# DLRM tower: all eight small tables made hot, first-tile feature transposes moved to their own PSUM bank, pack fill moved earlier among the turn fills, start-up reordered with an early ScalarE activation

A Trainium2 kernel in raw Bass, reviewed for correctness before it was run.

## The reference

~~~python
import numpy as np
import jax
import jax.numpy as jnp
def _softmax(x, axis=-1):
    return jax.nn.softmax(x, axis=axis)
def _gelu(x):
    return jax.nn.gelu(x, approximate=True)
def _silu(x):
    return jax.nn.silu(x)
def _sigmoid(x):
    return jax.nn.sigmoid(x)
def _layernorm(x, axis=-1, eps=1e-05):
    m = jnp.mean(x, axis=axis, keepdims=True)
    v = jnp.var(x, axis=axis, keepdims=True)
    return (x - m) / jnp.sqrt(v + eps)
def _scatter_add(tgt, idx, src, axis=0):
    return tgt.at[idx].add(src)
def _segment_sum(src, seg, n):
    return jax.ops.segment_sum(src, seg, n)
kernel_name = 'mk_dlrm_tower_d1_rec_r8_cfaab7'
def setup_inputs(seed: int=0):
    np.random.seed(seed)
    _w = jnp.asarray
    def _rec_inputs():
        import jax
        import jax.numpy as jnp
        _tk = jax.random.key(seed)
        ids = jnp.stack([jax.random.randint(jax.random.fold_in(_tk, 200 + f), (512,), 0, v, jnp.int32) for f, v in enumerate([1250, 12500, 1000, 1250, 125000, 1250, 1000, 1250, 12500, 1250, 1250, 1000, 1000, 1250, 12500, 12500, 1000, 12500, 12500, 12500, 12500, 1000, 1000, 1250, 1250, 1000, 1250])], axis=1)
        tbl_0 = 0.05 * jax.random.normal(jax.random.fold_in(_tk, 500 + 0), (1250, 128), jnp.float32)
        tbl_1 = 0.05 * jax.random.normal(jax.random.fold_in(_tk, 500 + 1), (12500, 128), jnp.float32)
        tbl_2 = 0.05 * jax.random.normal(jax.random.fold_in(_tk, 500 + 2), (1000, 128), jnp.float32)
        tbl_3 = 0.05 * jax.random.normal(jax.random.fold_in(_tk, 500 + 3), (1250, 128), jnp.float32)
        tbl_4 = 0.05 * jax.random.normal(jax.random.fold_in(_tk, 500 + 4), (125000, 128), jnp.float32)
        tbl_5 = 0.05 * jax.random.normal(jax.random.fold_in(_tk, 500 + 5), (1250, 128), jnp.float32)
        tbl_6 = 0.05 * jax.random.normal(jax.random.fold_in(_tk, 500 + 6), (1000, 128), jnp.float32)
        tbl_7 = 0.05 * jax.random.normal(jax.random.fold_in(_tk, 500 + 7), (1250, 128), jnp.float32)
        tbl_8 = 0.05 * jax.random.normal(jax.random.fold_in(_tk, 500 + 8), (12500, 128), jnp.float32)
        tbl_9 = 0.05 * jax.random.normal(jax.random.fold_in(_tk, 500 + 9), (1250, 128), jnp.float32)
        tbl_10 = 0.05 * jax.random.normal(jax.random.fold_in(_tk, 500 + 10), (1250, 128), jnp.float32)
        tbl_11 = 0.05 * jax.random.normal(jax.random.fold_in(_tk, 500 + 11), (1000, 128), jnp.float32)
        tbl_12 = 0.05 * jax.random.normal(jax.random.fold_in(_tk, 500 + 12), (1000, 128), jnp.float32)
        tbl_13 = 0.05 * jax.random.normal(jax.random.fold_in(_tk, 500 + 13), (1250, 128), jnp.float32)
        tbl_14 = 0.05 * jax.random.normal(jax.random.fold_in(_tk, 500 + 14), (12500, 128), jnp.float32)
        tbl_15 = 0.05 * jax.random.normal(jax.random.fold_in(_tk, 500 + 15), (12500, 128), jnp.float32)
        tbl_16 = 0.05 * jax.random.normal(jax.random.fold_in(_tk, 500 + 16), (1000, 128), jnp.float32)
        tbl_17 = 0.05 * jax.random.normal(jax.random.fold_in(_tk, 500 + 17), (12500, 128), jnp.float32)
        tbl_18 = 0.05 * jax.random.normal(jax.random.fold_in(_tk, 500 + 18), (12500, 128), jnp.float32)
        tbl_19 = 0.05 * jax.random.normal(jax.random.fold_in(_tk, 500 + 19), (12500, 128), jnp.float32)
        tbl_20 = 0.05 * jax.random.normal(jax.random.fold_in(_tk, 500 + 20), (12500, 128), jnp.float32)
        tbl_21 = 0.05 * jax.random.normal(jax.random.fold_in(_tk, 500 + 21), (1000, 128), jnp.float32)
        tbl_22 = 0.05 * jax.random.normal(jax.random.fold_in(_tk, 500 + 22), (1000, 128), jnp.float32)
        tbl_23 = 0.05 * jax.random.normal(jax.random.fold_in(_tk, 500 + 23), (1250, 128), jnp.float32)
        tbl_24 = 0.05 * jax.random.normal(jax.random.fold_in(_tk, 500 + 24), (1250, 128), jnp.float32)
        tbl_25 = 0.05 * jax.random.normal(jax.random.fold_in(_tk, 500 + 25), (1000, 128), jnp.float32)
        tbl_26 = 0.05 * jax.random.normal(jax.random.fold_in(_tk, 500 + 26), (1250, 128), jnp.float32)
        _rk = jax.random.fold_in(_tk, 7)
        r_bottom_mlp_out = 4.13588e-05 + 0.999923 * jax.random.normal(jax.random.fold_in(_rk, 101), (512, 128), jnp.float32)
        W_top1 = 0.0405887 * jax.random.normal(jax.random.fold_in(_tk, 801), (607, 512), jnp.float32)
        W_top2 = 0.0441942 * jax.random.normal(jax.random.fold_in(_tk, 802), (512, 256), jnp.float32)
        W_top3 = 0.0625 * jax.random.normal(jax.random.fold_in(_tk, 803), (256, 1), jnp.float32)
        b_top1 = jnp.zeros((512,), jnp.float32)
        b_top2 = jnp.zeros((256,), jnp.float32)
        return (r_bottom_mlp_out, ids, tbl_0, tbl_1, tbl_2, tbl_3, tbl_4, tbl_5, tbl_6, tbl_7, tbl_8, tbl_9, tbl_10, tbl_11, tbl_12, tbl_13, tbl_14, tbl_15, tbl_16, tbl_17, tbl_18, tbl_19, tbl_20, tbl_21, tbl_22, tbl_23, tbl_24, tbl_25, tbl_26, W_top1, b_top1, W_top2, b_top2, W_top3)
    r_bottom_mlp_out, ids, tbl_0, tbl_1, tbl_2, tbl_3, tbl_4, tbl_5, tbl_6, tbl_7, tbl_8, tbl_9, tbl_10, tbl_11, tbl_12, tbl_13, tbl_14, tbl_15, tbl_16, tbl_17, tbl_18, tbl_19, tbl_20, tbl_21, tbl_22, tbl_23, tbl_24, tbl_25, tbl_26, W_top1, b_top1, W_top2, b_top2, W_top3 = _rec_inputs()
    def _L0_rec_setup():
        import jax, jax.numpy as jnp
        import numpy as np
        NUM_FEATURES = 27
        def _tril_indices(F):
            idx = []
            for i in range(F):
                for j in range(i):
                    idx.append(i * F + j)
            return np.asarray(idx, dtype=np.int32)
        TRIL_IDX = _tril_indices(NUM_FEATURES)
        key = jax.random.key(seed)
        k1, k2 = jax.random.split(key)
        B, F, D = (8192, NUM_FEATURES, 128)
        features = jax.random.normal(k1, (B, F, D), dtype=jnp.float32)
        bottom_mlp_out = jax.random.normal(k2, (B, D), dtype=jnp.float32)
        return {'features': features, 'bottom_mlp_out': bottom_mlp_out}
    _L0_rec_all = _L0_rec_setup()
    _L0_rec_in = {k: v for k, v in _L0_rec_all.items() if k in ()}
    del _L0_rec_all
    return {'r_bottom_mlp_out': r_bottom_mlp_out, 'ids': ids, 'tbl_0': tbl_0, 'tbl_1': tbl_1, 'tbl_2': tbl_2, 'tbl_3': tbl_3, 'tbl_4': tbl_4, 'tbl_5': tbl_5, 'tbl_6': tbl_6, 'tbl_7': tbl_7, 'tbl_8': tbl_8, 'tbl_9': tbl_9, 'tbl_10': tbl_10, 'tbl_11': tbl_11, 'tbl_12': tbl_12, 'tbl_13': tbl_13, 'tbl_14': tbl_14, 'tbl_15': tbl_15, 'tbl_16': tbl_16, 'tbl_17': tbl_17, 'tbl_18': tbl_18, 'tbl_19': tbl_19, 'tbl_20': tbl_20, 'tbl_21': tbl_21, 'tbl_22': tbl_22, 'tbl_23': tbl_23, 'tbl_24': tbl_24, 'tbl_25': tbl_25, 'tbl_26': tbl_26, 'W_top1': W_top1, 'b_top1': b_top1, 'W_top2': W_top2, 'b_top2': b_top2, 'W_top3': W_top3}
def reference(r_bottom_mlp_out, ids, tbl_0, tbl_1, tbl_2, tbl_3, tbl_4, tbl_5, tbl_6, tbl_7, tbl_8, tbl_9, tbl_10, tbl_11, tbl_12, tbl_13, tbl_14, tbl_15, tbl_16, tbl_17, tbl_18, tbl_19, tbl_20, tbl_21, tbl_22, tbl_23, tbl_24, tbl_25, tbl_26, W_top1, b_top1, W_top2, b_top2, W_top3):
    import jax
    import jax.numpy as jnp
    def _L0_rec_ref(features, bottom_mlp_out):
        import jax, jax.numpy as jnp
        import numpy as np
        NUM_FEATURES = 27
        def _tril_indices(F):
            idx = []
            for i in range(F):
                for j in range(i):
                    idx.append(i * F + j)
            return np.asarray(idx, dtype=np.int32)
        TRIL_IDX = _tril_indices(NUM_FEATURES)
        B = features.shape[0]
        F = features.shape[1]
        interactions = jnp.einsum('bfd,bgd->bfg', features, features)
        interactions = interactions.reshape(B, F * F)
        x = interactions[:, TRIL_IDX]
        return jnp.concatenate([bottom_mlp_out, x], axis=1)
    e = jnp.stack([tbl_0[ids[:, 0]], tbl_1[ids[:, 1]], tbl_2[ids[:, 2]], tbl_3[ids[:, 3]], tbl_4[ids[:, 4]], tbl_5[ids[:, 5]], tbl_6[ids[:, 6]], tbl_7[ids[:, 7]], tbl_8[ids[:, 8]], tbl_9[ids[:, 9]], tbl_10[ids[:, 10]], tbl_11[ids[:, 11]], tbl_12[ids[:, 12]], tbl_13[ids[:, 13]], tbl_14[ids[:, 14]], tbl_15[ids[:, 15]], tbl_16[ids[:, 16]], tbl_17[ids[:, 17]], tbl_18[ids[:, 18]], tbl_19[ids[:, 19]], tbl_20[ids[:, 20]], tbl_21[ids[:, 21]], tbl_22[ids[:, 22]], tbl_23[ids[:, 23]], tbl_24[ids[:, 24]], tbl_25[ids[:, 25]], tbl_26[ids[:, 26]]], axis=1)
    z = _L0_rec_ref(e, r_bottom_mlp_out)
    z = z.reshape(z.shape[0], -1)
    h = jnp.concatenate([z, r_bottom_mlp_out], axis=1)
    h = jnp.maximum(h @ W_top1 + b_top1, 0.0)
    h = jnp.maximum(h @ W_top2 + b_top2, 0.0)
    y = h @ W_top3
    return y
_drawn_inputs = setup_inputs
def setup_inputs(seed=0):
    import zlib
    import numpy as np
    out = dict(_drawn_inputs(seed))
    spreads = {'b_top1': (0.0, 0.1), 'b_top2': (0.0, 0.1)}
    factors = {'tbl_0': 4.636,
     'tbl_1': 5.155,
     'tbl_2': 4.693,
     'tbl_3': 4.034,
     'tbl_4': 4.92,
     'tbl_5': 4.232,
     'tbl_6': 4.568,
     'tbl_7': 4.024,
     'tbl_8': 4.672,
     'tbl_9': 5.051,
     'tbl_10': 4.381,
     'tbl_11': 4.426,
     'tbl_12': 4.664,
     'tbl_13': 4.373,
     'tbl_14': 5.005,
     'tbl_15': 4.818,
     'tbl_16': 4.81,
     'tbl_17': 5.366,
     'tbl_18': 4.16,
     'tbl_19': 4.139,
     'tbl_20': 4.148,
     'tbl_21': 5.054,
     'tbl_22': 4.934,
     'tbl_23': 4.78,
     'tbl_24': 4.363,
     'tbl_25': 5.126,
     'tbl_26': 4.566}
    for name, (base, spread) in spreads.items():
        noise = np.random.default_rng([zlib.crc32(name.encode()), seed]).standard_normal(out[name].shape)
        drawn = base * np.exp(spread * noise) if base else spread * noise
        out[name] = jnp.asarray(drawn.astype(out[name].dtype))
    for name, factor in factors.items():
        out[name] = (out[name] * factor).astype(out[name].dtype)
    return out
~~~

## The kernel before

This version passed the check below.

~~~python
from contextlib import ExitStack
import concourse.bass as bass
from concourse import mybir
F = 27
D = 128
B = 512
FP = 32
QUADS = 128 // FP
CHUNKS = -(-F // QUADS)
PAIRS = F * (F - 1) // 2
G = F - 1
N1, N2 = 512, 256
NT1, NT2 = N1 // 128, N2 // 128
TILES = [128, 128, 128, 128]
VOCAB = [1250, 12500, 1000, 1250, 125000, 1250, 1000, 1250, 12500, 1250, 1250, 1000, 1000, 1250,
         12500, 12500, 1000, 12500, 12500, 12500, 12500, 1000, 1000, 1250, 1250, 1000, 1250]
HOT_CHUNKS = 8
HOT_TABLES = [f for f in range(F) if VOCAB[f] <= 128 * HOT_CHUNKS][:7]
COLD_TABLES = [f for f in range(F) if f not in HOT_TABLES]
HOT, COLD = len(HOT_TABLES), len(COLD_TABLES)
FEATURES = COLD_TABLES + HOT_TABLES
RAWS = 4
PACKS = [[0, 5, 6], [1, 4], [2, 3]]
PACKED = [[(f, g) for c in cs for g in range(4 * c, min(4 * c + 4, F - 1)) for f in range(g + 1, F)] for cs in PACKS]
assert sorted(p for ps in PACKED for p in ps) == [(f, g) for f in range(F) for g in range(f)]
assert max(map(len, PACKED)) < 128
ONES_ROW = len(PACKED[0])
SPAN = 8
BATCH = SPAN * QUADS
TRG = 4
TRS = -(-COLD // TRG)
MAXT = max(TILES)
START = [("hot", 0)]
for _i in range(1, HOT):
    START.append(("hot", _i))
    if _i - 1 < TRS:
        START.append(("turn", _i - 1))
START += [("turn", _j) for _j in range(HOT - 1, TRS)]
def hot_fill(i):
    return START.index(("hot", i))
def turn_fill(t, j):
    return START.index(("turn", j)) if t == 0 else len(START) + (TRS + 1) * (t - 1) + j
def pack_fill(t):
    return len(START) + (TRS + 1) * t + (TRS if t + 1 < len(TILES) else 0)
def copier(u):
    return 1 if u < len(START) else u % 2
def build(nc, bottom, ids, hot_ids, hot_offsets, hot_tables, cold_tables, packing, w1p, w1b, w2, b2, w3, out):
    fp32, fp32r, i32 = mybir.dt.float32, mybir.dt.float32r, mybir.dt.int32
    ALU = mybir.AluOpType
    ACT = mybir.ActivationFunctionType
    starts = [sum(TILES[:t]) for t in range(len(TILES))]
    batches = [n // BATCH for n in TILES]
    first_batch = [sum(batches[:t]) for t in range(len(TILES))]
    with ExitStack() as ctx:
        def sb(name, shape, dt=fp32):
            return ctx.enter_context(nc.sbuf_tensor(name, shape, dt))
        def ps(name, shape):
            return ctx.enter_context(nc.psum_tensor(name, shape, fp32))
        def sem(name):
            return ctx.enter_context(nc.semaphore(name))
        ids_sb = sb("ids_sb", [128, len(TILES), COLD], i32)
        hot_ids_sb = sb("hot_ids_sb", [128, HOT, B], i32)
        hot_offsets_sb = sb("hot_offsets_sb", [128, 2])
        shifted = sb("shifted", [128, 2, 2, B])
        raw = sb("raw", [128, RAWS, HOT_CHUNKS, D])
        upper = sb("upper", [128, 2, HOT_CHUNKS, D], fp32r)
        lower = sb("lower", [128, 2, HOT_CHUNKS, D], fp32r)
        onehot = sb("onehot", [128, HOT_CHUNKS, B], fp32r)
        gathered_sb = sb("gathered_sb", [128, 2, COLD, D])
        turned = sb("turned", [D, B, FP])
        pairs = sb("pairs", [128, CHUNKS, MAXT])
        bottom_sb = sb("bottom_sb", [128, B // 128, D])
        bottom_t = sb("bottom_t", [D, B])
        ident = sb("ident", [128, 128])
        packing_sb = sb("packing_sb", [128, CHUNKS, 128])
        packed = sb("packed", [128, len(PACKS), MAXT])
        w1p_sb = sb("w1p_sb", [128, len(PACKS), N1])
        w1b_sb = sb("w1b_sb", [D, 2, N1])
        w1s = sb("w1s", [D, N1])
        w2_sb = sb("w2_sb", [128, NT1, N2])
        b2_sb = sb("b2_sb", [128, NT2])
        w3_sb = sb("w3_sb", [128, NT2])
        h1 = sb("h1", [128, NT1, MAXT])
        h2 = sb("h2", [128, NT2, MAXT])
        y_sb = sb("y_sb", [1, B])
        feat_ps = ps("feat_ps", [128, 2, TRG, 128])
        prod_ps = ps("prod_ps", [128, 2, SPAN, 128])
        h1_ps = ps("h1_ps", [128, 512])
        h2_ps = ps("h2_ps", [128, 512])
        ids_loaded = sem("ids_loaded")
        hot_ids_loaded = [sem(f"hot_ids_loaded_{i}") for i in range(HOT)]
        hot_offsets_loaded = sem("hot_offsets_loaded")
        shifted_made = sem("shifted_made")
        packing_loaded = sem("packing_loaded")
        raw_loaded = [sem(f"raw_loaded_{r}") for r in range(RAWS)]
        upper_made = sem("upper_made")
        lower_made = sem("lower_made")
        onehot_made = sem("onehot_made")
        onehot_used = sem("onehot_used")
        bottom_loaded = sem("bottom_loaded")
        w1p_loaded = sem("w1p_loaded")
        w1b_loaded = sem("w1b_loaded")
        w2_loaded = sem("w2_loaded")
        small_loaded = sem("small_loaded")
        gathered = [[sem(f"gathered_{p}_{j}") for j in range(TRS)] for p in range(2)]
        ident_zeroed = sem("ident_zeroed")
        ident_made = sem("ident_made")
        pads_set = sem("pads_set")
        bottom_turned = sem("bottom_turned")
        bottom_copied = sem("bottom_copied")
        w1s_made = sem("w1s_made")
        feat_ready = sem("feat_ready")
        feat_copied = [sem("feat_copied_0"), sem("feat_copied_1")]
        prod_ready = sem("prod_ready")
        prod_copied = [sem("prod_copied_dve"), sem("prod_copied_act")]
        h1_summed = sem("h1_summed")
        h1_ready = sem("h1_ready")
        h2_summed = sem("h2_summed")
        h2_ready = sem("h2_ready")
        y_summed = sem("y_summed")
        y_ready = sem("y_ready")
        out_stored = sem("out_stored")
        block = ctx.enter_context(nc.Block())
        def group(j):
            return range(TRG * j, min(TRG * j + TRG, COLD))
        @block.sync
        def _(sp):
            sp.dma_start(ids_sb[:, :, :], ids.rearrange("(t p) f -> p t f", p=128)).then_inc(ids_loaded, 16)
            for i in range(HOT):
                sp.dma_start(hot_ids_sb[:, i, :], hot_ids[i].partition_broadcast(128)).then_inc(hot_ids_loaded[i], 16)
                if i >= RAWS:
                    sp.wait_ge(lower_made, i - RAWS + 1)
                sp.dma_start(raw[:, i % RAWS, :, :], hot_tables[i]).then_inc(raw_loaded[i % RAWS], 16)
            sp.dma_start(packing_sb[:, :, :], packing).then_inc(packing_loaded, 16)
            sp.dma_start(w1p_sb[:, :, :], w1p).then_inc(w1p_loaded, 16)
            sp.wait_ge(y_ready, len(TILES))
            sp.dma_start(out.rearrange("b o -> o b"), y_sb[:, :]).then_inc(out_stored, 16)
            sp.wait_ge(out_stored, 16)
        @block.gpsimd
        def _(pool):
            nc.gpsimd.memset(ident[:, :], 0.0).then_inc(ident_zeroed, 1)
            pool.wait_ge(ident_zeroed, 1)
            nc.gpsimd.affine_select(out=ident[:, :], in_=ident[:, :], compare_op=ALU.not_equal, fill=1.0,
                                    base=0, pattern=[[-1, 128]], channel_multiplier=1).then_inc(ident_made, 1)
            pool.wait_ge(ids_loaded, 16)
            for t, n in enumerate(TILES):
                for j in range(TRS):
                    if t >= 2:
                        pool.wait_ge(feat_ready, turn_fill(t - 2, j) + 1)
                    for f in group(j):
                        nc.gpsimd.indirect_dma_start(
                            out=gathered_sb[0:n, t % 2, f, :], out_offset=None, in_=cold_tables[f],
                            in_offset=bass.IndirectOffsetOnAxis(ap=ids_sb[0:n, t, f:f + 1], axis=0),
                        ).then_inc(gathered[t % 2][j], 16)
        def copy_turned(eng, copy, side, t, j):
            u, fs, n = turn_fill(t, j), group(j), TILES[t]
            if copier(u) == side:
                eng.wait_ge(feat_ready, u + 1)
                copy(turned[:, starts[t]:starts[t] + n, fs[0]:fs[-1] + 1].rearrange("p b f -> p f b"),
                     feat_ps[:, u % 2, 0:len(fs), 0:n]).then_inc(feat_copied[u % 2], 1)
        def copy_blocks(eng, copy, side, t, k):
            m = first_batch[t] + k
            eng.wait_ge(prod_ready, m + 1)
            for q in (2 * side, 2 * side + 1):
                for s in range(QUADS):
                    cs = len(range(s, G, QUADS))
                    src = prod_ps[FP * q:FP * (q + 1), m % 2, :, G * q + s:G * (q + 1):QUADS]
                    dst = pairs[FP * s:FP * (s + 1), 0:cs, BATCH * k + q:BATCH * (k + 1):QUADS]
                    last = copy(dst.rearrange("p c b -> p b c"), src)
            last.then_inc(prod_copied[side], 1)
        def turns_after(t, k):
            if t + 1 == len(TILES):
                return range(0)
            return range(k, k + 1 if k < batches[t] - 1 else TRS)
        def copy_packed(eng, copy, side, t):
            u = pack_fill(t)
            if copier(u) == side:
                eng.wait_ge(feat_ready, u + 1)
                copy(packed[:, :, 0:TILES[t]],
                     feat_ps[:, u % 2, 0:len(PACKS), 0:TILES[t]]).then_inc(feat_copied[u % 2], 1)
        @block.vector
        def _(dve):
            def make_lower(i):
                dve.wait_ge(upper_made, i + 1)
                nc.vector.tensor_tensor(lower[:, i % 2, :, :], raw[:, i % RAWS, :, :],
                                        upper[:, i % 2, :, :].bitcast(fp32), ALU.subtract).then_inc(lower_made, 1)
            def make_onehot(i):
                dve.wait_ge(shifted_made, i + 1)
                for c in range(0, HOT_CHUNKS, 2):
                    if i >= 1:
                        if c < HOT_CHUNKS - 2:
                            dve.wait_ge(onehot_used, (HOT_CHUNKS // 2 - 1) * (i - 1) + c // 2 + 1)
                        else:
                            dve.wait_ge(feat_ready, hot_fill(i - 1) + 1)
                    nc.vector.tensor_scalar(onehot[:, c:c + 2, :], shifted[:, i % 2, :, :], float(c), None,
                                            ALU.is_equal).then_inc(onehot_made, 1)
            nc.vector.memset(turned[:, :, F:FP], 0.0).then_inc(pads_set, 1)
            nc.vector.memset(pairs[FP * (G % QUADS):128, CHUNKS - 1, :], 1.0).then_inc(pads_set, 1)
            make_onehot(0)
            for i in range(HOT):
                make_lower(i)
                if i >= 1:
                    make_onehot(i)
            dve.wait_ge(w1b_loaded, 16)
            nc.vector.tensor_tensor(w1s[:, :], w1b_sb[:, 0, :], w1b_sb[:, 1, :], ALU.add).then_inc(w1s_made, 1)
            def copy_y(t):
                dve.wait_ge(y_summed, t + 1)
                nc.vector.tensor_copy(y_sb[0:1, starts[t]:starts[t] + TILES[t]],
                                      h2_ps[0:1, 256:256 + TILES[t]]).then_inc(y_ready, 1)
            for t, n in enumerate(TILES):
                for k in range(batches[t]):
                    copy_blocks(dve, nc.vector.tensor_copy, 0, t, k)
                    for j in turns_after(t, k):
                        copy_turned(dve, nc.vector.tensor_copy, 0, t + 1, j)
                copy_packed(dve, nc.vector.tensor_copy, 0, t)
                dve.wait_ge(h1_summed, t + 1)
                nc.vector.tensor_scalar(h1[:, :, 0:n], h1_ps[:, :].rearrange("p (a b) -> p a b", a=NT1)[:, :, 0:n],
                                        0.0, None, ALU.max).then_inc(h1_ready, 1)
                if t >= 1:
                    copy_y(t - 1)
            copy_y(len(TILES) - 1)
        @block.scalar
        def _(act):
            act.dma_start(hot_offsets_sb[:, :], hot_offsets).then_inc(hot_offsets_loaded, 16)
            act.dma_start(bottom_sb[:, :, :], bottom.rearrange("(c p) d -> p c d", p=128)).then_inc(bottom_loaded, 16)
            act.dma_start(b2_sb[:, :], b2.rearrange("(m p) -> p m", p=128), allow_slow_non_contiguous=True).then_inc(small_loaded, 16)
            act.dma_start(w3_sb[:, :], w3.rearrange("(m p) o -> p (m o)", p=128), allow_slow_non_contiguous=True).then_inc(small_loaded, 16)
            def copy(dst, src):
                return nc.scalar.activation(dst, src, ACT.Copy)
            def make_upper(i):
                act.wait_ge(raw_loaded[i % RAWS], 16 * (i // RAWS + 1))
                if i >= 2:
                    act.wait_ge(feat_ready, hot_fill(i - 2) + 1)
                copy(upper[:, i % 2, :, :], raw[:, i % RAWS, :, :]).then_inc(upper_made, 1)
            def make_shifted(i):
                act.wait_ge(hot_ids_loaded[i], 16)
                if i >= 2:
                    act.wait_ge(onehot_made, HOT_CHUNKS // 2 * (i - 1))
                for e in range(2):
                    last = nc.scalar.activation(shifted[:, i % 2, e, :], hot_ids_sb[:, i, :], ACT.Identity,
                                                bias=hot_offsets_sb[:, e:e + 1])
                last.then_inc(shifted_made, 1)
            act.wait_ge(hot_offsets_loaded, 16)
            make_shifted(0)
            make_upper(0)
            act.wait_ge(bottom_turned, 1)
            copy(bottom_t[:, :], h1_ps[:, :]).then_inc(bottom_copied, 1)
            make_shifted(1)
            make_upper(1)
            act.dma_start(w1b_sb[:, :, :], w1b).then_inc(w1b_loaded, 16)
            act.dma_start(w2_sb[:, :, :], w2.rearrange("(k p) n -> p k n", p=128)).then_inc(w2_loaded, 16)
            for u, (kind, i) in enumerate(START):
                if kind == "hot" and i + 2 < HOT:
                    make_shifted(i + 2)
                act.wait_ge(feat_ready, u + 1)
                if kind == "hot":
                    copy(turned[:, :, COLD + i], feat_ps[:, u % 2, :, :]).then_inc(feat_copied[u % 2], 1)
                    if i + 2 < HOT:
                        make_upper(i + 2)
                else:
                    fs, n = group(i), TILES[0]
                    copy(turned[:, 0:n, fs[0]:fs[-1] + 1].rearrange("p b f -> p f b"),
                         feat_ps[:, u % 2, 0:len(fs), 0:n]).then_inc(feat_copied[u % 2], 1)
            def layer_2(t):
                act.wait_ge(h2_summed, t + 1)
                for m in range(NT2):
                    nc.scalar.activation(h2[:, m, 0:TILES[t]], h2_ps[:, 128 * m:128 * m + TILES[t]], ACT.Relu,
                                         bias=b2_sb[:, m:m + 1]).then_inc(h2_ready, 1)
            act.wait_ge(small_loaded, 32)
            for t in range(len(TILES)):
                for k in range(batches[t]):
                    copy_blocks(act, copy, 1, t, k)
                    for j in turns_after(t, k):
                        copy_turned(act, copy, 1, t + 1, j)
                if t >= 1:
                    layer_2(t - 1)
                copy_packed(act, copy, 1, t)
            layer_2(len(TILES) - 1)
        @block.tensor
        def _(pe):
            def wait_bank(u):
                if u >= 2:
                    pe.wait_ge(feat_copied[u % 2], u // 2)
            def turn(t, j):
                u, n = turn_fill(t, j), TILES[t]
                pe.wait_ge(gathered[t % 2][j], 16 * len(group(j)) * (t // 2 + 1))
                wait_bank(u)
                for i, f in enumerate(group(j)):
                    last = nc.tensor.transpose(feat_ps[:, u % 2, i, 0:n], gathered_sb[0:n, t % 2, f, :],
                                               ident[0:n, 0:n])
                last.then_inc(feat_ready, 1)
            def pick(i):
                u = hot_fill(i)
                pe.wait_ge(upper_made, i + 1)
                pe.wait_ge(lower_made, i + 1)
                wait_bank(u)
                acc = feat_ps[:, u % 2, :, :]
                for c in range(HOT_CHUNKS):
                    if c % 2 == 0:
                        pe.wait_ge(onehot_made, HOT_CHUNKS // 2 * i + c // 2 + 1)
                    nc.tensor.matmul(acc, upper[:, i % 2, c, :], onehot[:, c, :], start=(c == 0), stop=False)
                    last = nc.tensor.matmul(acc, lower[:, i % 2, c, :], onehot[:, c, :], start=False,
                                            stop=(c == HOT_CHUNKS - 1))
                    if c % 2 == 1:
                        last.then_inc(onehot_used if c < HOT_CHUNKS - 1 else feat_ready, 1)
            def products(t, k):
                m = first_batch[t] + k
                if m >= 2:
                    pe.wait_ge(prod_copied[0], m - 1)
                    pe.wait_ge(prod_copied[1], m - 1)
                for i in range(SPAN):
                    b = starts[t] + BATCH * k + QUADS * i
                    last = nc.tensor.matmul(prod_ps[:, m % 2, i, 0:QUADS * G], turned[:, b:b + QUADS, :],
                                            turned[:, b:b + QUADS, 0:G], start=True, stop=True)
                last.then_inc(prod_ready, 1)
            def pack(t):
                u, n = pack_fill(t), TILES[t]
                wait_bank(u)
                pe.wait_ge(prod_copied[0], first_batch[t] + batches[t])
                pe.wait_ge(prod_copied[1], first_batch[t] + batches[t])
                for i, cs in enumerate(PACKS):
                    for c in cs:
                        last = nc.tensor.matmul(feat_ps[:, u % 2, i, 0:n], packing_sb[:, c, :], pairs[:, c, 0:n],
                                                start=(c == cs[0]), stop=(c == cs[-1]))
                last.then_inc(feat_ready, 1)
            def layer_1(t):
                n, u = TILES[t], pack_fill(t)
                if t >= 1:
                    pe.wait_ge(h1_ready, t)
                for c in range(-1, len(PACKS)):
                    if c == 0:
                        pe.wait_ge(feat_copied[u % 2], u // 2 + 1)
                    for a in range(NT1):
                        part = slice(128 * a, 128 * (a + 1))
                        weights, data = ((w1s[:, part], bottom_t[:, starts[t]:starts[t] + n]) if c < 0 else
                                         (w1p_sb[:, c, part], packed[:, c, 0:n]))
                        last = nc.tensor.matmul(h1_ps[:, 128 * a:128 * a + n], weights, data,
                                                start=(c < 0 and a == 0), stop=(c == len(PACKS) - 1),
                                                skip_group_check=True)
                last.then_inc(h1_summed, 1)
            def layer_2(t):
                n = TILES[t]
                if t >= 1:
                    pe.wait_ge(y_ready, t)
                pe.wait_ge(h1_ready, t + 1)
                for m in range(NT2):
                    for a in range(NT1):
                        last = nc.tensor.matmul(h2_ps[:, 128 * m:128 * m + n], w2_sb[:, a, 128 * m:128 * (m + 1)],
                                                h1[:, a, 0:n], start=(a == 0), stop=(a == NT1 - 1))
                last.then_inc(h2_summed, 1)
            def layer_3(t):
                n = TILES[t]
                pe.wait_ge(h2_ready, NT2 * (t + 1))
                for m in range(NT2):
                    last = nc.tensor.matmul(h2_ps[0:1, 256:256 + n], w3_sb[:, m:m + 1], h2[:, m, 0:n],
                                            start=(m == 0), stop=(m == NT2 - 1))
                last.then_inc(y_summed, 1)
            pe.wait_ge(ident_made, 1)
            pe.wait_ge(bottom_loaded, 16)
            for c in range(B // 128):
                last = nc.tensor.transpose(h1_ps[:, 128 * c:128 * (c + 1)], bottom_sb[:, c, :], ident[:, :])
            last.then_inc(bottom_turned, 1)
            for kind, i in START:
                if kind == "hot":
                    pick(i)
                else:
                    turn(0, i)
            pe.wait_ge(pads_set, 2)
            pe.wait_ge(packing_loaded, 16)
            pe.wait_ge(w1p_loaded, 16)
            pe.wait_ge(w2_loaded, 16)
            pe.wait_ge(small_loaded, 32)
            pe.wait_ge(w1s_made, 1)
            pe.wait_ge(bottom_copied, 1)
            for t in range(len(TILES)):
                last_fill = turn_fill(t, TRS - 1) if t else len(START) - 1
                for u in (last_fill - 1, last_fill):
                    pe.wait_ge(feat_copied[u % 2], u // 2 + 1)
                for k in range(batches[t]):
                    products(t, k)
                    for j in turns_after(t, k):
                        turn(t + 1, j)
                if t >= 1:
                    layer_2(t - 1)
                pack(t)
                layer_1(t)
                if t >= 1:
                    layer_3(t - 1)
            layer_2(len(TILES) - 1)
            layer_3(len(TILES) - 1)
def kernel(**inputs):
    import numpy as np
    import concourse.bacc as bacc
    from concourse.bass_utils import run_bass_kernel_spmd
    nc = bacc.Bacc("TRN2", target_bir_lowering=False, num_devices=1)
    arrays = {}
    def dram(name, a):
        arrays[name] = np.ascontiguousarray(a)
        return nc.dram_tensor(name, arrays[name].shape, mybir.dt.from_np(arrays[name].dtype), kind="ExternalInput").ap()
    w1 = np.asarray(inputs["W_top1"])
    w1p = np.zeros((128, len(PACKS), N1), w1.dtype)
    packing = np.zeros((QUADS, FP, CHUNKS, 128), np.float32)
    for c, rows in enumerate(PACKED):
        for r, (f, g) in enumerate(rows):
            hi, lo = max(FEATURES[f], FEATURES[g]), min(FEATURES[f], FEATURES[g])
            w1p[r, c] = w1[D + hi * (hi - 1) // 2 + lo]
            packing[g % QUADS, f, g // QUADS, r] = 1.0
    w1p[ONES_ROW, 0] = np.asarray(inputs["b_top1"])
    packing[G % QUADS, 0, G // QUADS, ONES_ROW] = 1.0
    w1b = np.stack([w1[:D], w1[D + PAIRS:]], axis=1)
    rows = 128 * HOT_CHUNKS
    hot = np.zeros((HOT, rows, D), np.float32)
    for i, f in enumerate(HOT_TABLES):
        hot[i, :VOCAB[f]] = np.asarray(inputs[f"tbl_{f}"])
    ids = np.asarray(inputs["ids"])
    args = [
        dram("bottom_dram", inputs["r_bottom_mlp_out"]),
        dram("ids_dram", ids[:, COLD_TABLES]),
        dram("hot_ids_dram", ids[:, HOT_TABLES].T),
        dram("hot_offsets_dram", -np.arange(rows, dtype=np.float32).reshape(128, HOT_CHUNKS)[:, :2]),
        dram("hot_tables_dram", hot.reshape(HOT, 128, HOT_CHUNKS, D)),
        [dram(f"tbl_{f}_dram", inputs[f"tbl_{f}"]) for f in COLD_TABLES],
        dram("packing_dram", packing.reshape(128, CHUNKS, 128)),
        dram("w1p_dram", w1p),
        dram("w1b_dram", w1b),
        dram("w2_dram", inputs["W_top2"]),
        dram("b2_dram", inputs["b_top2"]),
        dram("w3_dram", inputs["W_top3"]),
        nc.dram_tensor("y_dram", (B, 1), mybir.dt.float32, kind="ExternalOutput").ap(),
    ]
    build(nc, *args)
    r = run_bass_kernel_spmd(nc, [arrays], core_ids=[0])
    return r.results[0]["y_dram"]
~~~

## The change

The change takes the eighth 1000-row table off the indirect gathers and looks it up by the one-hot matmul like the other seven. Tile 0's gathered features are turned through `h2_ps`, idle until layer 2, so the hot fills alternate the two `feat_ps` banks undisturbed. The pack matmuls of each tile now come before the last two turns of the next tile, which shortens the path to layer 1. At the start, ScalarE runs one tiny `Identity` early to bring in its table, and the first hot table runs its upper halves before its lower halves are ready.

~~~diff
--- before.py
+++ after.py
@@ -14,9 +14,9 @@
 TILES = [128, 128, 128, 128]
 VOCAB = [1250, 12500, 1000, 1250, 125000, 1250, 1000, 1250, 12500, 1250, 1250, 1000, 1000, 1250,
          12500, 12500, 1000, 12500, 12500, 12500, 12500, 1000, 1000, 1250, 1250, 1000, 1250]
 HOT_CHUNKS = 8
-HOT_TABLES = [f for f in range(F) if VOCAB[f] <= 128 * HOT_CHUNKS][:7]
+HOT_TABLES = [f for f in range(F) if VOCAB[f] <= 128 * HOT_CHUNKS]
 COLD_TABLES = [f for f in range(F) if f not in HOT_TABLES]
 HOT, COLD = len(HOT_TABLES), len(COLD_TABLES)
 FEATURES = COLD_TABLES + HOT_TABLES
 RAWS = 4
@@ -29,22 +29,15 @@
 BATCH = SPAN * QUADS
 TRG = 4
 TRS = -(-COLD // TRG)
 MAXT = max(TILES)
-START = [("hot", 0)]
-for _i in range(1, HOT):
-    START.append(("hot", _i))
-    if _i - 1 < TRS:
-        START.append(("turn", _i - 1))
-START += [("turn", _j) for _j in range(HOT - 1, TRS)]
-def hot_fill(i):
-    return START.index(("hot", i))
+PACK_AT = TRS - 2
 def turn_fill(t, j):
-    return START.index(("turn", j)) if t == 0 else len(START) + (TRS + 1) * (t - 1) + j
+    return HOT + (TRS + 1) * (t - 1) + j + (j >= PACK_AT)
 def pack_fill(t):
-    return len(START) + (TRS + 1) * t + (TRS if t + 1 < len(TILES) else 0)
+    return HOT + (TRS + 1) * t + (PACK_AT if t + 1 < len(TILES) else 0)
 def copier(u):
-    return 1 if u < len(START) else u % 2
+    return u % 2
 def build(nc, bottom, ids, hot_ids, hot_offsets, hot_tables, cold_tables, packing, w1p, w1b, w2, b2, w3, out):
     fp32, fp32r, i32 = mybir.dt.float32, mybir.dt.float32r, mybir.dt.int32
     ALU = mybir.AluOpType
     ACT = mybir.ActivationFunctionType
@@ -105,13 +98,16 @@
         gathered = [[sem(f"gathered_{p}_{j}") for j in range(TRS)] for p in range(2)]
         ident_zeroed = sem("ident_zeroed")
         ident_made = sem("ident_made")
         pads_set = sem("pads_set")
+        table_warm = sem("table_warm")
         bottom_turned = sem("bottom_turned")
         bottom_copied = sem("bottom_copied")
         w1s_made = sem("w1s_made")
         feat_ready = sem("feat_ready")
         feat_copied = [sem("feat_copied_0"), sem("feat_copied_1")]
+        turn0_ready = sem("turn0_ready")
+        turn0_copied = sem("turn0_copied")
         prod_ready = sem("prod_ready")
         prod_copied = [sem("prod_copied_dve"), sem("prod_copied_act")]
         h1_summed = sem("h1_summed")
         h1_ready = sem("h1_ready")
@@ -145,9 +141,12 @@
             pool.wait_ge(ids_loaded, 16)
             for t, n in enumerate(TILES):
                 for j in range(TRS):
                     if t >= 2:
-                        pool.wait_ge(feat_ready, turn_fill(t - 2, j) + 1)
+                        if t == 2:
+                            pool.wait_ge(turn0_ready, j + 1)
+                        else:
+                            pool.wait_ge(feat_ready, turn_fill(t - 2, j) + 1)
                     for f in group(j):
                         nc.gpsimd.indirect_dma_start(
                             out=gathered_sb[0:n, t % 2, f, :], out_offset=None, in_=cold_tables[f],
                             in_offset=bass.IndirectOffsetOnAxis(ap=ids_sb[0:n, t, f:f + 1], axis=0),
@@ -167,18 +166,23 @@
                     src = prod_ps[FP * q:FP * (q + 1), m % 2, :, G * q + s:G * (q + 1):QUADS]
                     dst = pairs[FP * s:FP * (s + 1), 0:cs, BATCH * k + q:BATCH * (k + 1):QUADS]
                     last = copy(dst.rearrange("p c b -> p b c"), src)
             last.then_inc(prod_copied[side], 1)
+        def first_turns(i):
+            return range(max(i - 1, 0), min(i, TRS) if i < HOT - 1 else TRS)
         def turns_after(t, k):
             if t + 1 == len(TILES):
                 return range(0)
-            return range(k, k + 1 if k < batches[t] - 1 else TRS)
+            return range(k, k + 1) if k < PACK_AT else range(0)
         def copy_packed(eng, copy, side, t):
             u = pack_fill(t)
             if copier(u) == side:
                 eng.wait_ge(feat_ready, u + 1)
                 copy(packed[:, :, 0:TILES[t]],
                      feat_ps[:, u % 2, 0:len(PACKS), 0:TILES[t]]).then_inc(feat_copied[u % 2], 1)
+            if t + 1 < len(TILES):
+                for j in range(PACK_AT, TRS):
+                    copy_turned(eng, copy, side, t + 1, j)
         @block.vector
         def _(dve):
             def make_lower(i):
                 dve.wait_ge(upper_made, i + 1)
@@ -190,13 +194,13 @@
                     if i >= 1:
                         if c < HOT_CHUNKS - 2:
                             dve.wait_ge(onehot_used, (HOT_CHUNKS // 2 - 1) * (i - 1) + c // 2 + 1)
                         else:
-                            dve.wait_ge(feat_ready, hot_fill(i - 1) + 1)
+                            dve.wait_ge(feat_ready, i)
                     nc.vector.tensor_scalar(onehot[:, c:c + 2, :], shifted[:, i % 2, :, :], float(c), None,
                                             ALU.is_equal).then_inc(onehot_made, 1)
+            nc.vector.memset(pairs[FP * (G % QUADS):128, CHUNKS - 1, :], 1.0).then_inc(pads_set, 1)
             nc.vector.memset(turned[:, :, F:FP], 0.0).then_inc(pads_set, 1)
-            nc.vector.memset(pairs[FP * (G % QUADS):128, CHUNKS - 1, :], 1.0).then_inc(pads_set, 1)
             make_onehot(0)
             for i in range(HOT):
                 make_lower(i)
                 if i >= 1:
@@ -229,9 +233,9 @@
                 return nc.scalar.activation(dst, src, ACT.Copy)
             def make_upper(i):
                 act.wait_ge(raw_loaded[i % RAWS], 16 * (i // RAWS + 1))
                 if i >= 2:
-                    act.wait_ge(feat_ready, hot_fill(i - 2) + 1)
+                    act.wait_ge(feat_ready, i - 1)
                 copy(upper[:, i % 2, :, :], raw[:, i % RAWS, :, :]).then_inc(upper_made, 1)
             def make_shifted(i):
                 act.wait_ge(hot_ids_loaded[i], 16)
                 if i >= 2:
@@ -239,8 +243,10 @@
                 for e in range(2):
                     last = nc.scalar.activation(shifted[:, i % 2, e, :], hot_ids_sb[:, i, :], ACT.Identity,
                                                 bias=hot_offsets_sb[:, e:e + 1])
                 last.then_inc(shifted_made, 1)
+            act.wait_ge(pads_set, 1)
+            nc.scalar.activation(h2[96:128, 0, 0:1], pairs[96:128, CHUNKS - 1, 0:1], ACT.Identity).then_inc(table_warm, 1)
             act.wait_ge(hot_offsets_loaded, 16)
             make_shifted(0)
             make_upper(0)
             act.wait_ge(bottom_turned, 1)
@@ -248,20 +254,20 @@
             make_shifted(1)
             make_upper(1)
             act.dma_start(w1b_sb[:, :, :], w1b).then_inc(w1b_loaded, 16)
             act.dma_start(w2_sb[:, :, :], w2.rearrange("(k p) n -> p k n", p=128)).then_inc(w2_loaded, 16)
-            for u, (kind, i) in enumerate(START):
-                if kind == "hot" and i + 2 < HOT:
+            for i in range(HOT):
+                if i + 2 < HOT:
                     make_shifted(i + 2)
-                act.wait_ge(feat_ready, u + 1)
-                if kind == "hot":
-                    copy(turned[:, :, COLD + i], feat_ps[:, u % 2, :, :]).then_inc(feat_copied[u % 2], 1)
-                    if i + 2 < HOT:
-                        make_upper(i + 2)
-                else:
-                    fs, n = group(i), TILES[0]
+                act.wait_ge(feat_ready, i + 1)
+                copy(turned[:, :, COLD + i], feat_ps[:, i % 2, :, :]).then_inc(feat_copied[i % 2], 1)
+                if i + 2 < HOT:
+                    make_upper(i + 2)
+                for j in first_turns(i):
+                    fs, n = group(j), TILES[0]
+                    act.wait_ge(turn0_ready, j + 1)
                     copy(turned[:, 0:n, fs[0]:fs[-1] + 1].rearrange("p b f -> p f b"),
-                         feat_ps[:, u % 2, 0:len(fs), 0:n]).then_inc(feat_copied[u % 2], 1)
+                         h2_ps[:, :].rearrange("p (i b) -> p i b", i=TRG)[:, 0:len(fs), 0:n]).then_inc(turn0_copied, 1)
             def layer_2(t):
                 act.wait_ge(h2_summed, t + 1)
                 for m in range(NT2):
                     nc.scalar.activation(h2[:, m, 0:TILES[t]], h2_ps[:, 128 * m:128 * m + TILES[t]], ACT.Relu,
@@ -281,28 +287,36 @@
             def wait_bank(u):
                 if u >= 2:
                     pe.wait_ge(feat_copied[u % 2], u // 2)
             def turn(t, j):
-                u, n = turn_fill(t, j), TILES[t]
+                n = TILES[t]
                 pe.wait_ge(gathered[t % 2][j], 16 * len(group(j)) * (t // 2 + 1))
-                wait_bank(u)
+                if t == 0:
+                    bank = h2_ps[:, :].rearrange("p (i b) -> p i b", i=TRG)
+                    if j >= 1:
+                        pe.wait_ge(turn0_copied, j)
+                else:
+                    bank = feat_ps[:, turn_fill(t, j) % 2, :, :]
+                    wait_bank(turn_fill(t, j))
                 for i, f in enumerate(group(j)):
-                    last = nc.tensor.transpose(feat_ps[:, u % 2, i, 0:n], gathered_sb[0:n, t % 2, f, :],
-                                               ident[0:n, 0:n])
-                last.then_inc(feat_ready, 1)
+                    last = nc.tensor.transpose(bank[:, i, 0:n], gathered_sb[0:n, t % 2, f, :], ident[0:n, 0:n])
+                last.then_inc(turn0_ready if t == 0 else feat_ready, 1)
             def pick(i):
-                u = hot_fill(i)
+                wait_bank(i)
+                acc = feat_ps[:, i % 2, :, :]
+                steps = [(h, c) for c in range(HOT_CHUNKS) for h in (upper, lower)] if i else \
+                        [(h, c) for h in (upper, lower) for c in range(HOT_CHUNKS)]
                 pe.wait_ge(upper_made, i + 1)
-                pe.wait_ge(lower_made, i + 1)
-                wait_bank(u)
-                acc = feat_ps[:, u % 2, :, :]
-                for c in range(HOT_CHUNKS):
-                    if c % 2 == 0:
+                if i >= 1:
+                    pe.wait_ge(lower_made, i + 1)
+                for n, (half, c) in enumerate(steps):
+                    if half is upper and c % 2 == 0:
                         pe.wait_ge(onehot_made, HOT_CHUNKS // 2 * i + c // 2 + 1)
-                    nc.tensor.matmul(acc, upper[:, i % 2, c, :], onehot[:, c, :], start=(c == 0), stop=False)
-                    last = nc.tensor.matmul(acc, lower[:, i % 2, c, :], onehot[:, c, :], start=False,
-                                            stop=(c == HOT_CHUNKS - 1))
-                    if c % 2 == 1:
+                    if i == 0 and half is lower and c == 0:
+                        pe.wait_ge(lower_made, 1)
+                    last = nc.tensor.matmul(acc, half[:, i % 2, c, :], onehot[:, c, :], start=(n == 0),
+                                            stop=(n == len(steps) - 1))
+                    if half is lower and c % 2 == 1:
                         last.then_inc(onehot_used if c < HOT_CHUNKS - 1 else feat_ready, 1)
             def products(t, k):
                 m = first_batch[t] + k
                 if m >= 2:
@@ -359,31 +373,35 @@
             pe.wait_ge(bottom_loaded, 16)
             for c in range(B // 128):
                 last = nc.tensor.transpose(h1_ps[:, 128 * c:128 * (c + 1)], bottom_sb[:, c, :], ident[:, :])
             last.then_inc(bottom_turned, 1)
-            for kind, i in START:
-                if kind == "hot":
-                    pick(i)
-                else:
-                    turn(0, i)
+            for i in range(HOT):
+                pick(i)
+                for j in first_turns(i):
+                    turn(0, j)
             pe.wait_ge(pads_set, 2)
             pe.wait_ge(packing_loaded, 16)
             pe.wait_ge(w1p_loaded, 16)
             pe.wait_ge(w2_loaded, 16)
             pe.wait_ge(small_loaded, 32)
             pe.wait_ge(w1s_made, 1)
             pe.wait_ge(bottom_copied, 1)
             for t in range(len(TILES)):
-                last_fill = turn_fill(t, TRS - 1) if t else len(START) - 1
+                last_fill = turn_fill(t, TRS - 1) if t else HOT - 1
                 for u in (last_fill - 1, last_fill):
                     pe.wait_ge(feat_copied[u % 2], u // 2 + 1)
+                if t == 0:
+                    pe.wait_ge(turn0_copied, TRS)
                 for k in range(batches[t]):
                     products(t, k)
                     for j in turns_after(t, k):
                         turn(t + 1, j)
                 if t >= 1:
                     layer_2(t - 1)
                 pack(t)
+                if t + 1 < len(TILES):
+                    for j in range(PACK_AT, TRS):
+                        turn(t + 1, j)
                 layer_1(t)
                 if t >= 1:
                     layer_3(t - 1)
             layer_2(len(TILES) - 1)
~~~

## The check

The check is the build for the chip, then a run in the instruction-level simulator with its race detector on. The run must end, and the outputs must be finite and agree with the reference within bounds. The ways it can end:

A. it passes
B. a data race: two accesses to the same memory (SBUF, PSUM or DRAM) that nothing orders, a PSUM bank conflict among them
C. a semaphore race: a wait that different increments can meet, or an increment or clear that is not ordered with a wait and can change what the wait sees
D. deadlock or hang: instructions wait on each other for ever, whether the build finds the cycle, the simulator stops, or the run times out
E. NaN or inf turns up in an output or on the way
F. wrong values: finite, but they differ from the reference by more than the check allows
G. a read of memory that was never written or still holds another tile's data, or an access out of bounds
H. the build refuses the kernel: no space, an operand or instruction that the hardware rules do not allow, or a check of the builder such as low-precision accumulation
I. the chip stops the program with an error

## The review, before the run

**Constants.** Eight vocabularies are at most 1024, so HOT=8, COLD=19, TRS=5, PACK_AT=3. The last group has three features, and both `turn` and its copies use `len(group(j))`. SBUF comes to about 194 KB per partition and PSUM to exactly eight banks, so both fit.

**Fill numbering.** Hot fills are 0–7.
- Turns of tile 1 are 8, 9, 10, 12, 13, with pack 0 at 11.
- Turns of tile 2 are 14, 15, 16, 18, 19, with pack 1 at 17.
- Turns of tile 3 are 20, 21, 22, 24, 25, with pack 2 at 23. Pack 3 is 26.

TensorE issues them in exactly this order: `turns_after` gives j=0..2, then `pack(t)`, then `range(PACK_AT, TRS)`. Each fill raises `feat_ready` once, and tile 0's turns raise `turn0_ready` instead. The waits `i`, `i - 1` and `i + 1` on `feat_ready` therefore name the right picks.

**`feat_ps` banks.** `wait_bank(u)` asks for `u // 2` copies of the same parity.
- ScalarE makes every odd copy and hot copies 0, 2, 4, 6. VectorE makes the later even ones.
- VectorE's first increment of `feat_copied[0]` (fill 8) follows TensorE's wait for 4, so the two engines' increments are ordered.

**Pack deadlock.** Fill 13 needs pack copy 11 on ScalarE.
- That copy waits only for `feat_ready` 12, and `pack` raises it before turn 13.
- In later tiles ScalarE first runs `layer_2(t - 1)`, whose matmuls TensorE issues before `pack`.
- VectorE copies fill 12 before it waits on `h1_summed`, and TensorE issues that turn before `layer_1`. There is no cycle.
- Tile 3 asks for 13 even copies before fill 26 and 14 after it; the counts agree.

**`h2_ps` in tile 0.** `turn(0, j)` waits `turn0_copied` ≥ j, and ScalarE waits `turn0_ready` ≥ j+1. `first_turns` gives 0,1,2,3,4 at i=1..5 and nothing elsewhere, on both engines. TensorE waits `turn0_copied` ≥ 5 before the first products, so both the read of `turned` and the later `layer_2(0)` write are covered.

**Products.** For t=0 the waits are 4 and 4 on `feat_copied`. For t=1 they are 7 and 7, covering fills 12 and 13 and all earlier ones.

**Hot pipeline.**
- Raw slots are reloaded after `lower_made` ≥ i−3.
- `upper` slot reuse waits for pick i−2, and `lower` inherits this through `upper_made`.
- `shifted` reuse waits for `4*(i-1)` one-hot writes.
- In pick 0 each `onehot_used` increment hangs on a lower matmul, after both halves read that chunk pair. The count stays three per table plus one `feat_ready`.
- Reordering the sum is harmless, since one row is selected.

**Gathers.** Tile 2 waits `turn0_ready` j+1 and tile 3 waits `turn_fill(1, j) + 1`. Both follow the TensorE read of the buffer being replaced. The `gathered` totals use each group's own length.

**`pairs`, `packed`, `h1`, `h2`.** Copies of tile t+1 wait for `prod_ready`, which TensorE raises after `pack(t)`. `packed` is rewritten only after a later `pack`, which follows `layer_1(t)`. The layer 2 and 3 handshakes are unchanged.

**Early activation.** It reads `pairs[96:128, 6, 0:1]`. The memset of `pairs[64:128, 6, :]` is now VectorE's first instruction, so `pads_set` ≥ 1 names it. Copies for s=2,3 write only six chunks, so these bytes are never rewritten. The value written to `h2` is overwritten by `layer_2(0)`. That write is ordered by ScalarE's queue and by the chain through `shifted_made`, one-hot, pick and `feat_ready`. Nobody waits on `table_warm`, which does no harm.

**Numerics.** The eighth hot table uses the same upper/lower split as the other seven, and its rows are padded with zeros.

**Least trusted place.** The early `Identity` is the only non-Copy activation with a default bias, and it starts at partition 96. If the builder supplies that bias as a per-partition constant, its partitions or ordering might be objected to. Nothing in the code shows such an objection.

Chances: A 88%, B 3%, C 2%, D 2%, E 0.5%, F 1.5%, G 1%, H 1.5%, I 0.5%.

Forecast: A.

## The result

The version passed the check.

## Why

The check passed, so every count below met its wait in that run. No variant with a line left out was run, so the slips named here are read from the code.

**Fill numbers.** `turn_fill` adds `(j >= PACK_AT)` and `pack_fill` adds `PACK_AT`, with PACK_AT = 3. For tile 1 the turns are fills 8, 9, 10, 12, 13 and the pack of tile 0 is fill 11. TensorE issues that same order: three turns between the product batches, then `pack(t)`, then `range(PACK_AT, TRS)`.

**Copy order around the pack.** On ScalarE the copy of fill 11 comes before the copy of fill 13, because the two late turns are copied at the end of `copy_packed`. On TensorE, `wait_bank(13)` asks for six copies on `feat_copied[1]`: fills 1, 3, 5, 7, 9 and 11. It comes before that turn's matmuls and its `feat_ready` increment. Had the late turns been copied before the packed copy, ScalarE would wait for the fourteenth `feat_ready` with copy 11 still ahead of it. TensorE would wait for copy 11 before raising that increment, and the run would hang.

**Tile 0 in `h2_ps`.** There is one bank, and each turn after the first waits `pe.wait_ge(turn0_copied, j)`. ScalarE waits `act.wait_ge(turn0_ready, j + 1)`. `first_turns` yields j = 0 to 4 at i = 1 to 5 on both engines. TensorE asks for `turn0_copied` ≥ 5 before any product, so tile 0's cold features are in `turned` and the bank is free for layer 2; the hot ones are covered by the two waits for 4 on `feat_copied`. Without the wait on `turn0_copied`, a transpose could overwrite the bank under ScalarE's read.

**Meaning of `feat_ready` in the hot phase.** `dve.wait_ge(feat_ready, i)` means that pick i−1 has ended only because tile 0's turns raise `turn0_ready` instead. If they still raised `feat_ready`, picks 0 and 1 with turn 0 would give 3. The last one-hot pair could then be rewritten for table 3 while pick 2 still read it.

**Pick 0.** It runs all upper halves first, but `if half is lower and c % 2 == 1` places each `onehot_used` increment on the last matmul that reads the pair of chunks. On an upper matmul, the increment would free a pair that the lower matmul still needs. VectorE makes `lower` 0 before it touches the one-hots of table 1, so the later `pe.wait_ge(lower_made, 1)` can be met.

**The early activation.** ScalarE waits `act.wait_ge(pads_set, 1)` and reads `pairs[96:128, CHUNKS - 1, 0:1]`. The memset of `pairs` was moved ahead of that of `turned`, so the first increment belongs to `pairs`. In the old order the count 1 would name `turned`, and nothing would order the read after its write. The block copies for s = 2 and 3 cover six chunks, so they never touch chunk 6 there. The scratch write to `h2` is replaced by `layer_2(0)`.

**Not settled.** The result gives no error figure and no timing, so neither the margin on the values nor the gain from the new order is known.

## On a chip

The pass does not show the chip's rounding in the float32r upper/lower split or in the fp32 matmuls; nothing shown gives those figures. VectorE and ScalarE may read the same `prod_ps` banks at once, but in different 32-partition quadrants by `for q in (2 * side, 2 * side + 1)`, which the Trainium skill, page "PSUM — Partial Sum Buffer", reports as running clean on trn2. A run on a chip was not made.

## The review in hindsight

The forecast was right. The step that decided it was writing out the fill numbers for all four tiles and laying them against the order in which TensorE issues turns and packs. The bank counts and the claim that there is no cycle both rest on that table, together with the copy order on each engine.

The place named as least trusted, the default bias of the early `Identity` at partition 96, rested on a guess about the builder. The passing check closed it for the build and the simulator.

Two points were thinner than the rest. The `h2` scratch write was called ordered "by ScalarE's queue and by the chain"; it did not say how the two join. The chain starts at the later activation that raises `shifted_made`, and nothing waits on `table_warm`, so the queue is needed to put the scratch write before that activation. The Trainium skill, page "VectorE: DVE Perf Modes", warns that queue order does not make a read after a write on one engine safe, and it cites a ScalarE accumulator case; the pair here is two writes, which that warning does not cover.

The review also did not say why transposes in `h2_ps` leave layer 2's accumulation sound. Its first matmul of each group has `start=(a == 0)`, and the groups run one after another, so earlier bit state in that bank does not matter.

## What to carry to other kernels

When a change moves work between numbered fills, write out the new numbers for every trip and compare them with the issue order on the producer and with the copy order on each consumer. When some producers move to another semaphore, check again what each remaining count names. A wait for less than the full count names a particular write only through the order of the increments, so moving one producer can change its meaning. When a loop is reordered so that a buffer's readers spread out, check that the release still hangs on the last reader.
